# The last pair's hidden-activation quantisation products moved from GpSimd to the Vector engine in both FFN passes

A Trainium2 kernel in raw Bass, reviewed for correctness before it was run.

## The reference

~~~python
import numpy as np
import jax
import jax.numpy as jnp
def _softmax(x, axis=-1):
    return jax.nn.softmax(x, axis=axis)
def _gelu(x):
    return jax.nn.gelu(x, approximate=True)
def _silu(x):
    return jax.nn.silu(x)
def _sigmoid(x):
    return jax.nn.sigmoid(x)
def _layernorm(x, axis=-1, eps=1e-05):
    m = jnp.mean(x, axis=axis, keepdims=True)
    v = jnp.var(x, axis=axis, keepdims=True)
    return (x - m) / jnp.sqrt(v + eps)
def _scatter_add(tgt, idx, src, axis=0):
    return tgt.at[idx].add(src)
def _segment_sum(src, seg, n):
    return jax.ops.segment_sum(src, seg, n)
kernel_name = 'mk_macaron_d1_jaxref_r8_33ab12'
def setup_inputs(seed: int=0):
    np.random.seed(seed)
    _w = jnp.asarray
    def _L0_attn_setup():
        import jax, jax.numpy as jnp
        import numpy as np
        B, N, D = (4, 512, 128)
        EPS = 1e-05
        key = jax.random.key(seed)
        kx, kq, kk, kv, ka, kg, ko = jax.random.split(key, 7)
        s = D ** (-0.5)
        return {'x': jax.random.normal(kx, (B, N, D), dtype=jnp.float32), 'gamma': jnp.ones((D,), dtype=jnp.float32), 'wq': jax.random.normal(kq, (D, D), dtype=jnp.float32) * s, 'wk': jax.random.normal(kk, (D, D), dtype=jnp.float32) * s, 'wv': jax.random.normal(kv, (D, D), dtype=jnp.float32) * s, 'wa': jax.random.normal(ka, (D, 2 * D), dtype=jnp.float32) * s, 'wg': jax.random.normal(kg, (D, D), dtype=jnp.float32) * s, 'wo': jax.random.normal(ko, (D, D), dtype=jnp.float32) * s}
    _L0_attn_in = _L0_attn_setup()
    def _L0_ffn_setup():
        import jax, jax.numpy as jnp
        import numpy as np
        BLOCK = 16
        _GRID = jnp.array([0.0, 0.5, 1.0, 1.5, 2.0, 3.0, 4.0, 6.0], dtype=jnp.float32)
        _MID = jnp.array([0.25, 0.75, 1.25, 1.75, 2.5, 3.5, 5.0], dtype=jnp.float32)
        def fp4_quant_dequant(x):
            shape = x.shape
            xb = x.reshape(shape[:-1] + (shape[-1] // BLOCK, BLOCK))
            scale = jnp.max(jnp.abs(xb), axis=-1, keepdims=True) / 6.0
            scale = jnp.maximum(scale, jnp.float32(1e-12))
            xn = xb / scale
            idx = jnp.searchsorted(_MID, jnp.abs(xn))
            q = _GRID[idx] * jnp.sign(xn) * scale
            return q.reshape(shape)
        def fp4_linear(x, w):
            xq = fp4_quant_dequant(x)
            wq = fp4_quant_dequant(w)
            return jnp.einsum('bsk,nk->bsn', xq, wq)
        key = jax.random.key(seed)
        k1, k2, k3, k4 = jax.random.split(key, 4)
        H, I = (128, 352)
        x = jax.random.normal(k1, (4, 512, H), dtype=jnp.float32)
        w_gate = jax.random.normal(k2, (I, H), dtype=jnp.float32) * 0.02
        w_up = jax.random.normal(k3, (I, H), dtype=jnp.float32) * 0.02
        w_down = jax.random.normal(k4, (H, I), dtype=jnp.float32) * 0.02
        return {'x': x, 'w_gate': w_gate, 'w_up': w_up, 'w_down': w_down}
    _L0_ffn_in = _L0_ffn_setup()
    _d = {'L0_attn_x': _L0_attn_in['x'], 'L0_attn_gamma': _L0_attn_in['gamma'], 'L0_attn_wq': _L0_attn_in['wq'], 'L0_attn_wk': _L0_attn_in['wk'], 'L0_attn_wv': _L0_attn_in['wv'], 'L0_attn_wa': _L0_attn_in['wa'], 'L0_attn_wg': _L0_attn_in['wg'], 'L0_attn_wo': _L0_attn_in['wo'], 'L0_ffn_w_gate': _L0_ffn_in['w_gate'], 'L0_ffn_w_up': _L0_ffn_in['w_up'], 'L0_ffn_w_down': _L0_ffn_in['w_down']}
    _x0 = _d['L0_attn_x']
    _d['L0_attn_x'] = jax.random.normal(jax.random.fold_in(jax.random.key(seed), 1), (8, 256, 128), dtype=_x0.dtype)
    del _x0
    return _d
def reference(L0_attn_x, L0_attn_gamma, L0_attn_wq, L0_attn_wk, L0_attn_wv, L0_attn_wa, L0_attn_wg, L0_attn_wo, L0_ffn_w_gate, L0_ffn_w_up, L0_ffn_w_down):
    def _L0_attn_ref(x, gamma, wq, wk, wv, wa, wg, wo):
        import jax, jax.numpy as jnp
        import numpy as np
        B, N, D = (4, 512, 128)
        EPS = 1e-05
        dim = x.shape[-1]
        inv_norm = jax.lax.rsqrt(jnp.sum(jnp.square(x), axis=-1, keepdims=True) + EPS)
        xn = inv_norm * x * gamma * dim ** 0.5
        q = xn @ wq
        k = xn @ wk
        v = xn @ wv
        a = xn @ wa
        g = xn @ wg
        a_real, a_imag = jnp.split(a, 2, axis=-1)
        a_complex = jax.lax.complex(a_real, a_imag)
        magnitude = jax.nn.sigmoid(jnp.abs(a_complex))
        phase = jnp.angle(a_complex)
        a_complex = jax.lax.complex(magnitude * jnp.cos(phase), magnitude * jnp.sin(phase))
        kv_ = (k * v).astype(a_complex.dtype)
        def binary_operator(e_i, e_j):
            a_i, kv_i = e_i
            a_j, kv_j = e_j
            return (a_j * a_i, a_j * kv_i + kv_j)
        _, y = jax.lax.associative_scan(binary_operator, (a_complex, kv_), axis=1)
        y = q * jnp.real(y)
        y = y * jax.nn.silu(g)
        return y @ wo
    def _L0_ffn_ref(x, w_gate, w_up, w_down):
        import jax, jax.numpy as jnp
        import numpy as np
        BLOCK = 16
        _GRID = jnp.array([0.0, 0.5, 1.0, 1.5, 2.0, 3.0, 4.0, 6.0], dtype=jnp.float32)
        _MID = jnp.array([0.25, 0.75, 1.25, 1.75, 2.5, 3.5, 5.0], dtype=jnp.float32)
        def fp4_quant_dequant(x):
            shape = x.shape
            xb = x.reshape(shape[:-1] + (shape[-1] // BLOCK, BLOCK))
            scale = jnp.max(jnp.abs(xb), axis=-1, keepdims=True) / 6.0
            scale = jnp.maximum(scale, jnp.float32(1e-12))
            xn = xb / scale
            idx = jnp.searchsorted(_MID, jnp.abs(xn))
            q = _GRID[idx] * jnp.sign(xn) * scale
            return q.reshape(shape)
        def fp4_linear(x, w):
            xq = fp4_quant_dequant(x)
            wq = fp4_quant_dequant(w)
            return jnp.einsum('bsk,nk->bsn', xq, wq)
        gate = fp4_linear(x, w_gate)
        y = fp4_linear(x, w_up)
        h = jax.nn.silu(gate) * y
        return fp4_linear(h, w_down)
    x = L0_attn_x
    x = x + 0.5 * _L0_ffn_ref(_layernorm(x, axis=-1), L0_ffn_w_gate, L0_ffn_w_up, L0_ffn_w_down)
    x = x + _L0_attn_ref(_layernorm(x, axis=-1), L0_attn_gamma, L0_attn_wq, L0_attn_wk, L0_attn_wv, L0_attn_wa, L0_attn_wg, L0_attn_wo)
    x = x + 0.5 * _L0_ffn_ref(_layernorm(x, axis=-1), L0_ffn_w_gate, L0_ffn_w_up, L0_ffn_w_down)
    return x
_drawn_inputs = setup_inputs
def setup_inputs(seed=0):
    import zlib
    import numpy as np
    out = dict(_drawn_inputs(seed))
    spreads = {'L0_attn_gamma': (1.0, 0.2)}
    factors = {'L0_ffn_w_gate': 4.936, 'L0_ffn_w_up': 4.626, 'L0_ffn_w_down': 4.722}
    for name, (base, spread) in spreads.items():
        noise = np.random.default_rng([zlib.crc32(name.encode()), seed]).standard_normal(out[name].shape)
        drawn = base * np.exp(spread * noise) if base else spread * noise
        out[name] = jnp.asarray(drawn.astype(out[name].dtype))
    for name, factor in factors.items():
        out[name] = (out[name] * factor).astype(out[name].dtype)
    return out
~~~

## The kernel before

This version passed the check below.

Parts that the change does not touch are left out, as marked.

~~~python
from contextlib import ExitStack
import concourse.bass as bass
import numpy as np
from concourse import mybir
ALU = mybir.AluOpType
ACT = mybir.ActivationFunctionType
AX = mybir.AxisListType
F32 = mybir.dt.float32
BF16 = mybir.dt.bfloat16
P = 128
BANK = 512
BLOCK = 16
EPS = 1e-5
SIXTH = float(np.float32(1.0 / 6.0))
SCALE_MIN = 1e-12
TIE_DOWN = 1.0 + 2.0 ** -22
SQUARE_SCALE = float(2.0 ** 11 / np.sqrt(6.0))
MAGIC = float(2 ** 15 * round(4.0 / 3.0 * 2 ** 22 / 2 ** 15))
TO_INTEGER = float(1.5 * 2 ** 23)
TINY = 1e-18
def wait(eng, sem, value):
    if isinstance(value, int) and value <= 0:
        return
    eng.wait_ge(sem, value)
def macaron(nc, x, gamma, wq, wk, wv, wa, wg, wo, w_gate, w_up, w_down, out):
    B, N, D = x.shape
    I = w_gate.shape[0]
    assert D == P and N == 2 * P
    TILES = B * N // P
    PAIRS = TILES // 2
    XB = 2 * D // BLOCK
    HB = 2 * I // BLOCK
    PD = 2 * D
    PI = 2 * I
    CH = [(c, min(P, I - c)) for c in range(0, I, P)]
    NCH = len(CH)
    GU_COLS = 2 * NCH * D
    W_COLS = GU_COLS + I
    REST = CH[-1][1]
    LOADS = 4
    TL = TILES // LOADS
    CHUNK = BANK
    CHUNKS = B * N // CHUNK
    SEQS = CHUNK // N
    CHUNK_TILES = CHUNK // P
    x_v = x.rearrange("b (s p) d -> p (b s) d", p=P)
    out_v = out.rearrange("b (s p) d -> p (b s) d", p=P)
    with ExitStack() as ctx:
        def sb(name, shape, dt=F32):
            return ctx.enter_context(nc.sbuf_tensor(name, shape, dt))
        def sem(name):
            return ctx.enter_context(nc.semaphore(name))
        psum = ctx.enter_context(nc.psum_tensor("psum", [P, 8, BANK], F32))
# ... lines 54 to 91 left out
        silu = sb("silu", [P, 2, 2, I])
        hid = sb("hid", [P, 2, PI])
        h_amax = sb("h_amax", [P, 2, HB])
        h_nscale = sb("h_nscale", [P, 2, HB])
        h_inv = sb("h_inv", [P, 2, HB])
        h_val = sb("h_val", [P, 2, PI])
        h_sq = sb("h_sq", [P, 2, PI], BF16)
        h_round = sb("h_round", [P, 2, PI])
        h_fp4 = sb("h_fp4", [P, 2, PI])
        h_T = sb("h_T", [P, 2, 2, NCH, P])
        L = B * N
# ... lines 103 to 121 left out
        GATE, UP, XT, HT, DOWN = 0, 2, 4, 5, 7
        A_RI, A_QK, A_VG = (0, 3), (1, 5), (2, 6)
        A_XT = 4
        A_OUT = (5, 6, 7, 5)
# ... lines 126 to 152 left out
        w_ready = sem("w_ready")
        ht_pad = sem("ht_pad")
        stated = sem("stated")
        varied = sem("varied")
        pair_stated = [sem(f"pair_stated{t}") for t in range(2)]
        pair_varied = [sem(f"pair_varied{t}") for t in range(2)]
        norm_squared = sem("norm_squared")
        mean_turned = sem("mean_turned")
        norm_ready = sem("norm_ready")
        x_normed = sem("x_normed")
        x_amaxed = sem("x_amaxed")
        x_scaled = sem("x_scaled")
        x_inverse = sem("x_inverse")
        x_valued = sem("x_valued")
        x_squared = sem("x_squared")
        x_added = sem("x_added")
        x_rounded = sem("x_rounded")
        x_fp4ed = sem("x_fp4ed")
        x_turned = sem("x_turned")
        x_T_ready = sem("x_T_ready")
        gate_up = sem("gate_up")
        silu_ready = sem("silu_ready")
        hid_ready = sem("hid_ready")
        h_amaxed = sem("h_amaxed")
        h_scaled = sem("h_scaled")
        h_inverse = sem("h_inverse")
        h_valued = sem("h_valued")
        h_squared = sem("h_squared")
        h_added = sem("h_added")
        h_rounded = sem("h_rounded")
        h_fp4ed = sem("h_fp4ed")
        h_turned = sem("h_turned")
        h_T_ready = sem("h_T_ready")
        down_ready = sem("down_ready")
        ffn_added = sem("ffn_added")
        a_normed = sem("a_normed")
        a_turned = sem("a_turned")
        a_T_ready = sem("a_T_ready")
        projected = sem("projected")
        a_squared = sem("a_squared")
        real_ready = sem("real_ready")
        qk_copied = sem("qk_copied")
        gate_ready = sem("gate_ready")
        kv_ready = sem("kv_ready")
        side_ready = sem("side_ready")
        radius2_ready = sem("radius2_ready")
        q_gate_ready = sem("q_gate_ready")
        y_half_ready = sem("y_half_ready")
        radius_ready = sem("radius_ready")
        denom_ready = sem("denom_ready")
        log_ready = sem("log_ready")
        recip_ready = sem("recip_ready")
        product_ready = sem("product_ready")
        t0_ready = sem("t0_ready")
        tangent_ready = sem("tangent_ready")
        atan_ready = sem("atan_ready")
        tanh_ready = sem("tanh_ready")
        turn_ready = sem("turn_ready")
        coef_ready = sem("coef_ready")
        coef_cut = sem("coef_cut")
        angle_ready = sem("angle_ready")
        whole_ready = sem("whole_ready")
        frac_ready = sem("frac_ready")
        abs_ready = sem("abs_ready")
        cos_ready = sem("cos_ready")
        sin_ready = sem("sin_ready")
        kv_turned = sem("kv_turned")
        scanned = sem("scanned")
        sin_back = sem("sin_back")
        cos_back = sem("cos_back")
        y_sum = sem("y_sum")
        y_ready = sem("y_ready")
        attn_out = sem("attn_out")
        attn_added = sem("attn_added")
        def wait_apart(eng, sem, value):
            eng.wait_ge(consts, 1)
            eng.wait_ge(sem, value)
        def there(k):
            return not isinstance(k, int) or 0 <= k < PAIRS
        def steps(eng, first, step):
            for k in range(2):
                step(first + k, k, k)
            with eng.Fori((first + 2) // 2, (first + PAIRS - 2) // 2) as j:
                for s in range(2):
                    step(2 * j + s, 2 * j + (s - first), s)
            for k in range(PAIRS - 2, PAIRS + 2):
                step(first + k, k, k % 2)
        def blocks(ap, n):
            return ap.rearrange("p (b k) -> p b k", k=BLOCK)
        def spread(ap, n):
            return ap.unsqueeze(2).to_broadcast([P, n, BLOCK])
        def deferred(i):
            return isinstance(i, int) and i >= PAIRS - 2
        block = ctx.enter_context(nc.Block())
        @block.sync
        def _(sp):
            for n in range(LOADS):
                sp.dma_start(x_tok[:, n * TL:(n + 1) * TL, :], x_v[:, n * TL:(n + 1) * TL, :]).then_inc(x_in[n], 16)
                if n == 0:
                    sp.dma_start(w_raw[:, NCH * D:(2 * NCH - 1) * D].rearrange("p (c k) -> p c k", k=D),
                                 w_up[0:(NCH - 1) * P, :].rearrange("(c p) k -> p c k", p=P)).then_inc(w_in, 16)
                    sp.dma_start(w_raw[0:REST, (2 * NCH - 1) * D:2 * NCH * D], w_up[(NCH - 1) * P:I, :]).then_inc(w_in, 16)
            sp.dma_start(gamma_col[:, :], gamma.rearrange("(p o) -> p o", o=1)).then_inc(gamma_in, 16)
            for n, w in enumerate((wq, wk, wv, wg)):
                sp.dma_start(proj_raw[:, 2 + n, :], w).then_inc(proj_in, 16)
            sp.dma_start(proj_raw[:, 0:2, :], wa.rearrange("k (c n) -> k c n", c=2)).then_inc(proj_in, 16)
            sp.dma_start(wo_sb[:, :], wo).then_inc(proj_in, 16)
            with sp.Fori(0, PAIRS) as i:
                sp.wait_ge(ffn_added, PAIRS + 3 + i)
                sp.dma_start(out_v[:, bass.ds(2 * i, 2), :], x_tok[:, bass.ds(2 * i, 2), :]).then_inc(out_done, 16)
            sp.wait_ge(out_done, 16 * PAIRS)
        @block.tensor
        def _(pe):
            def turn_x(i, slot):
                pe.wait_ge(x_fp4ed, i + 1)
                wait(pe, x_T_ready, i)
                for t in range(2):
                    mm = nc.tensor.transpose(psum[:, XT, t * P:(t + 1) * P],
                                             x_fp4[:, slot, t * D:(t + 1) * D], ident[:, :])
                mm.then_inc(x_turned, 1)
            def gate_up_mm(i, slot, t):
                if t == 0:
                    pe.wait_ge(x_T_ready, i + 1)
                    wait(pe, hid_ready, i)
                nc.tensor.matmul(psum[:, GATE + t, 0:I], x_T[:, slot, t * P:(t + 1) * P], gate_T[:, :],
                                 start=True, stop=True)
                nc.tensor.matmul(psum[:, UP + t, 0:I], x_T[:, slot, t * P:(t + 1) * P], up_T[:, :],
                                 start=True, stop=True).then_inc(gate_up, 1)
            def turn_h(i, slot):
                pe.wait_ge(h_fp4ed, i + 1)
                pe.wait_ge(h_T_ready, i + 1)
                for t in range(2):
                    for c, (at, n) in enumerate(CH):
                        mm = nc.tensor.transpose(psum[0:n, HT + t, c * P:(c + 1) * P],
                                                 h_fp4[:, slot, t * I + at:t * I + at + n], ident[:, :])
                mm.then_inc(h_turned, 1)
            def down_mm(i, slot):
                pe.wait_ge(h_T_ready, i + 2)
                pe.wait_ge(ffn_added, i + 2)
                for t in range(2):
                    for c, (at, n) in enumerate(CH):
                        mm = nc.tensor.matmul(psum[:, DOWN, t * D:(t + 1) * D],
                                              h_T[0:n, slot, t, c, :], down_T[0:n, c, :],
                                              start=(c == 0), stop=(c == NCH - 1))
                mm.then_inc(down_ready, 1)
            def ffn(first):
                def step(i, k, slot):
                    if there(k + 1):
                        turn_x(i + 1, 1 - slot)
                    if there(k - 2):
                        turn_h(i - 2, slot)
                    if there(k + 1):
                        gate_up_mm(i + 1, 1 - slot, 0)
                    if there(k - 2):
                        down_mm(i - 2, slot)
                    if there(k + 1):
                        gate_up_mm(i + 1, 1 - slot, 1)
                    if first > 0 and isinstance(k, int) and k == 1:
                        pe.wait_ge(attn_added, CHUNKS)
                    if first == 0 and isinstance(k, int) and k == PAIRS - 2:
                        turn_a(0, 0)
                    if first == 0 and isinstance(k, int) and k == PAIRS - 1:
                        pe.wait_ge(proj_ready, 1)
                        project(0, 0)
                    if first == 0 and isinstance(k, int) and k == PAIRS:
                        turn_a(1, 1)
                turn_x(first, 0)
                if first == 0:
                    pe.wait_ge(w_ready, 2)
                else:
                    pe.wait_ge(kv_ready, PAIRS)
                    pe.wait_ge(q_gate_ready, PAIRS)
                for t in range(2):
                    gate_up_mm(first, 0, t)
                if first == 0:
                    turn_down_weights()
                    pe.wait_ge(w_ready, 4)
                    pe.wait_ge(ht_pad, 1)
                else:
                    project_out(2)
                    project_out(3)
                steps(pe, first, step)
            def turn_down_weights():
                pe.wait_ge(w_fp4ed, 2)
                for c, (at, n) in enumerate(CH):
                    mm = nc.tensor.transpose(psum[0:n, DOWN, c * P:(c + 1) * P],
                                             w_raw[:, GU_COLS + at:GU_COLS + at + n], ident[:, :])
                mm.then_inc(w_turned, 1)
            def turn_a(i, slot):
                pe.wait_ge(a_normed, 2 * i + 2)
                wait(pe, a_T_ready, i)
                for t in range(2):
                    at = (2 * i + t) * D
                    mm = nc.tensor.transpose(psum[:, A_XT, t * P:(t + 1) * P], a_norm[:, at:at + D], ident[:, :])
                mm.then_inc(a_turned, 1)
            def project(i, slot):
# ... lines 349 to 355 left out
                for bank, half, w in ((A_RI, 0, 0), (A_RI, 1, 1), (A_QK, 0, 2), (A_QK, 1, 3), (A_VG, 0, 4), (A_VG, 1, 5)):
                    mm = nc.tensor.matmul(psum[:, bank[slot], half * N:(half + 1) * N], proj_w[:, w, :],
                                          a_T[:, slot, :], start=True, stop=True)
                mm.then_inc(projected, 1)
            def project_out(c):
                pe.wait_ge(y_ready, c + 1)
                wait(pe, attn_added, c - 2)
                for t in range(CHUNK_TILES):
                    at = c * CHUNK + t * P
                    mm = nc.tensor.matmul(psum[:, A_OUT[c], t * D:(t + 1) * D], y_out[:, at:at + P], wo_sb[:, :],
                                          start=True, stop=True)
                mm.then_inc(attn_out, 1)
            pe.wait_ge(ident_ready, 1)
            pe.wait_ge(w_fp4ed, 1)
            for m in range(2):
                for c, (at, n) in enumerate(CH):
                    mm = nc.tensor.transpose(psum[:, GATE + m, at:at + n],
                                             w_raw[0:n, (m * NCH + c) * D:(m * NCH + c + 1) * D], ident[0:n, 0:n])
                mm.then_inc(w_turned, 1)
# ... lines 375 to 388 left out
        def _(act):
# ... lines 390 to 407 left out
                nc.scalar.activation(gate[:, slot, :], psum[:, A_VG[slot], N:2 * N], ACT.Silu).then_inc(gate_ready, 1)
            def take(i, slot):
                act.wait_ge(projected, i + 1)
                wait(act, kv_ready, i - 1)
                wait(act, q_gate_ready, i - 1)
                wait(act, radius2_ready, i - 1)
                nc.scalar.copy(qk[:, slot, :, :].rearrange("p h n -> p (h n)"), psum[:, A_QK[slot], :]).then_inc(qk_copied, 1)
                nc.scalar.activation(a_sq[:, slot, :, :].rearrange("p h n -> p (h n)"), psum[:, A_RI[slot], :],
                                     ACT.Square).then_inc(a_squared, 1)
                if not deferred(i):
                    silu_of_gate(slot)
            def norm_x(i, k, slot, first):
                if slot == 0:
                    wait_apart(act, norm_ready, k + 2 if first == 0 else k + 2 + 2 * (CHUNKS + PAIRS))
                for t in range(2):
                    at = bass.ds(2 * k + t, 1)
                    nc.scalar.activation(x_norm[:, slot, t * D:(t + 1) * D], x_tok[:, at, :].rearrange("p a b -> p (a b)"),
                                         ACT.Identity, scale=norm_scale[:, at], bias=norm_shift[:, at]
                                         ).then_inc(x_normed, 1)
            def square_x(i, slot):
                act.wait_ge(x_valued, i + 1)
                nc.scalar.activation(x_sq[:, slot, :], x_val[:, slot, :], ACT.Square,
                                     scale=SQUARE_SCALE).then_inc(x_squared, 1)
            def copy_x(i, slot):
                act.wait_ge(x_turned, i + 1)
                wait(act, gate_up, 2 * i - 2)
                nc.scalar.copy(x_T[:, slot, :], xT_ps).then_inc(x_T_ready, 1)
            def silu_gate(i, slot):
                act.wait_ge(gate_up, 2 * i + 2)
                nc.scalar.activation(silu[:, slot, :, :], gate_ps, ACT.Silu).then_inc(silu_ready, 1)
            def square_h(i, slot):
                act.wait_ge(h_valued, i + 1)
                nc.scalar.activation(h_sq[:, slot, :], h_val[:, slot, :], ACT.Square,
                                     scale=SQUARE_SCALE).then_inc(h_squared, 1)
            def copy_h(i, slot):
                act.wait_ge(h_turned, i + 3)
                act.wait_ge(down_ready, i + 1)
                nc.scalar.copy(h_T[:, slot, :, :, :].rearrange("p t c k -> p t (c k)"), hT_ps).then_inc(h_T_ready, 1)
            def ffn(first):
                def step(i, k, slot):
                    if there(k + 2):
                        norm_x(i + 2, k + 2, slot, first)
                    if there(k + 1):
                        copy_x(i + 1, 1 - slot)
                    if there(k - 1):
                        square_h(i - 1, 1 - slot)
                    if there(k - 2):
                        copy_h(i - 2, slot)
                    if there(k + 2):
                        square_x(i + 2, slot)
                    if there(k + 1):
                        silu_gate(i + 1, 1 - slot)
                    if first == 0 and isinstance(k, int) and k == PAIRS - 2:
                        copy_a(0, 0)
                    if first == 0 and isinstance(k, int) and k == PAIRS:
                        take(0, 0)
                        copy_a(1, 1)
                norm_x(first, 0, 0, first)
                norm_x(first + 1, 1, 1, first)
                if first == 0:
                    square_weights(1, 0, GU_COLS)
                square_x(first, 0)
                square_x(first + 1, 1)
# ... lines 471 to 526 left out
                nc.scalar.activation(cosine[:, at], turns[:, at], ACT.Abs).then_inc(abs_ready, 1)
                nc.scalar.activation(sine[:, at], turns[:, at], ACT.Sin, scale=float(2 * np.pi)).then_inc(sin_ready, 1)
                act.wait_ge(abs_ready, c + 1)
                nc.scalar.activation(cosine[:, at], cosine[:, at], ACT.Sin, scale=float(-2 * np.pi),
                                     bias=half_pi[:, 0:1]).then_inc(cos_ready, 1)
            ffn(PAIRS)
        @block.gpsimd
        def _(pool):
            def layer_norm_scale(c, first):
                n = CHUNK_TILES
                at = slice(c * n, (c + 1) * n)
                count = c + 1 if first == 0 else CHUNKS + PAIRS + c + 1
                turned = c + 1 if first == 0 else CHUNKS + c + 1
                pool.wait_ge(varied, turned * n)
                nc.gpsimd.tensor_scalar(norm_sq[:, at], mean_var[:, at, 1], EPS, None, ALU.add).then_inc(norm_squared, 1)
                nc.gpsimd.tensor_scalar(norm_shift[:, at], mean_var[:, at, 0], -1.0, None, ALU.mult).then_inc(mean_turned, 1)
                pool.wait_ge(norm_squared, count)
                nc.gpsimd.tensor_tensor(norm_scale[:, at], norm_sq[:, at], minus_half[:, 0:n], ALU.pow).then_inc(norm_ready, 1)
                pool.wait_ge(mean_turned, turned)
                pool.wait_ge(norm_ready, 2 * count - 1)
                nc.gpsimd.tensor_tensor(norm_shift[:, at], norm_shift[:, at], norm_scale[:, at], ALU.mult
                                        ).then_inc(norm_ready, 1)
            def value_x(i, slot):
                pool.wait_ge(x_inverse, i + 1)
                nc.gpsimd.tensor_tensor(blocks(x_val[:, slot, :], XB), blocks(x_norm[:, slot, :], XB),
                                        spread(x_inv[:, slot, :], XB), ALU.mult).then_inc(x_valued, 1)
            def fp4_x(i, slot):
                pool.wait_ge(x_rounded, i + 1)
                wait(pool, x_turned, i - 1)
                nc.gpsimd.tensor_tensor(blocks(x_fp4[:, slot, :], XB), blocks(x_round[:, slot, :], XB),
                                        spread(x_nscale[:, slot, :], XB), ALU.mult).then_inc(x_fp4ed, 1)
            def value_h(i, slot):
                pool.wait_ge(h_inverse, i + 1)
                nc.gpsimd.tensor_tensor(blocks(h_val[:, slot, :], HB), blocks(hid[:, slot, :], HB),
                                        spread(h_inv[:, slot, :], HB), ALU.mult).then_inc(h_valued, 1)
            def fp4_h(i, slot):
                pool.wait_ge(h_rounded, i + 1)
                pool.wait_ge(h_turned, i + 1)
                nc.gpsimd.tensor_tensor(blocks(h_fp4[:, slot, :], HB), blocks(h_round[:, slot, :], HB),
                                        spread(h_nscale[:, slot, :], HB), ALU.mult).then_inc(h_fp4ed, 1)
            def attn_norm_scale(i, slot, varied):
                at = bass.ds(2 * i, 2)
                wait_apart(pool, pair_varied[0], varied)
                wait_apart(pool, pair_varied[1], varied)
                nc.gpsimd.tensor_scalar(pair_sq[:, slot, :], pair_mean_var[:, slot, :, 1], D + EPS, EPS * EPS,
                                        ALU.mult, ALU.add).then_inc(norm_squared, 1)
                nc.gpsimd.tensor_copy(mean[:, at], pair_mean_var[:, slot, :, 0]).then_inc(norm_ready, 1)
                pool.wait_ge(norm_squared, i + (CHUNKS + 1))
                nc.gpsimd.tensor_tensor(norm_scale[:, at], pair_sq[:, slot, :], minus_half[:, 0:2], ALU.pow
                                        ).then_inc(norm_ready, 1)
            def ffn(first):
                def step(i, k, slot):
                    if there(k + 2):
                        value_x(i + 2, slot)
                    if there(k):
                        value_h(i, slot)
                    if there(k + 2):
                        fp4_x(i + 2, slot)
                    if there(k - 1):
                        fp4_h(i - 1, 1 - slot)
                    if there(k - 2) and first == 0:
                        attn_norm_scale(i - 2, slot, i + 1)
                    if first > 0 and isinstance(k, int) and k < 2:
                        layer_norm_scale(2 + k, PAIRS)
                for s in range(2):
                    value_x(first + s, s)
                if first > 0:
                    layer_norm_scale(1, PAIRS)
                for s in range(2):
                    fp4_x(first + s, s)
                if first == 0:
                    for c in range(1, CHUNKS):
                        layer_norm_scale(c, 0)
                    pool.wait_ge(gamma_in, 16)
                    nc.gpsimd.tensor_scalar(gamma_s[:, :], gamma_col[:, :], float(np.float32(np.sqrt(D))), None, ALU.mult
                                            ).then_inc(gamma_ready, 1)
                steps(pool, first, step)
            nc.gpsimd.memset(warm[:, :], 0.0).then_inc(warm_zero, 1)
            nc.gpsimd.memset(ident[:, :], 0.0).then_inc(ident_zero, 1)
            nc.gpsimd.memset(minus_half[:, :], -0.5).then_inc(consts, 1)
            nc.gpsimd.memset(half_pi[:, :], float(np.pi / 2)).then_inc(consts, 1)
            nc.gpsimd.memset(tiny[:, :], TINY).then_inc(consts, 1)
            nc.gpsimd.memset(zeros[:, :], 0.0).then_inc(consts, 1)
            pool.wait_ge(ident_zero, 1)
            nc.gpsimd.affine_select(out=ident[:, :], in_=ident[:, :], compare_op=ALU.not_equal, fill=1.0,
                                    base=0, pattern=[[-1, P]], channel_multiplier=1).then_inc(ident_ready, 1)
            pool.wait_ge(consts, 1)
            layer_norm_scale(0, 0)
            ffn(0)
            def square_sum(i, slot):
                at = bass.ds(i * N, N)
                pool.wait_ge(a_squared, i + 1)
                nc.gpsimd.tensor_tensor(radius[:, at], a_sq[:, slot, 0, :], a_sq[:, slot, 1, :], ALU.add
                                        ).then_inc(radius2_ready, 1)
            def gate_q(i, slot):
                at = bass.ds(i * N, N)
                pool.wait_ge(qk_copied, i + 1)
                pool.wait_ge(gate_ready, i + 1)
                nc.gpsimd.tensor_tensor(q_gate[:, at], qk[:, slot, 0, :], gate[:, slot, :], ALU.mult
                                        ).then_inc(q_gate_ready, 1)
            with pool.Fori(0, PAIRS // 2 - 1) as j:
                i = 2 * j
                for s in range(2):
# ... lines 630 to 633 left out
            for c in range(CHUNKS):
                at = bass.ds(c * CHUNK, CHUNK)
                pool.wait_ge(recip_ready, c + 1)
                pool.wait_ge(y_half_ready, 2 * c + 2)
                nc.gpsimd.tensor_tensor(y_half[:, at], y_half[:, at], recip[:, at], ALU.mult).then_inc(t0_ready, 1)
            for c in range(CHUNKS):
                at = bass.ds(c * CHUNK, CHUNK)
                pool.wait_ge(atan_ready, c + 1)
                nc.gpsimd.tensor_scalar(turns[:, at], turns[:, at], float(1.0 / np.pi), 0.0, ALU.mult, ALU.add
                                        ).then_inc(turn_ready, 1)
            gate_q(PAIRS - 2, 0)
            gate_q(PAIRS - 1, 1)
            def turn_kv(c):
                at = bass.ds(c * CHUNK, CHUNK)
                pool.wait_ge(sin_ready, c + 1)
                nc.gpsimd.tensor_tensor(y_half[:, at], kv[:, at], sine[:, at], ALU.mult).then_inc(kv_turned, 1)
                pool.wait_ge(cos_ready, c + 1)
                nc.gpsimd.tensor_tensor(denom[:, at], kv[:, at], cosine[:, at], ALU.mult).then_inc(kv_turned, 1)
            def sine_back(c):
                at = bass.ds(c * CHUNK, CHUNK)
                pool.wait_ge(scanned, 2 * c + 1)
                nc.gpsimd.tensor_tensor(y_half[:, at], sine[:, at], tangent[:, at], ALU.mult).then_inc(sin_back, 1)
            turn_kv(0)
            for c in range(CHUNKS):
# ... lines 658 to 664 left out
        def _(dve):
            dve.sem_inc(h_T_ready, 1)
            dve.sem_inc(pair_stated[0], 2)
            dve.sem_inc(pair_stated[1], 2)
            dve.sem_inc(pair_varied[0], 2)
            dve.sem_inc(pair_varied[1], 2)
            dve.sem_inc(ffn_added, 2)
            dve.sem_inc(down_ready, 2)
            dve.sem_inc(h_turned, 2)
            nc.vector.memset(psum[REST:P, HT:HT + 2, (NCH - 1) * P:NCH * P], 0.0).then_inc(ht_pad, 1)
            nc.vector.memset(w_raw[REST:P, (NCH - 1) * D:NCH * D], 0.0).then_inc(w_pad, 1)
# ... lines 676 to 683 left out
            def normed(out, t):
                at = bass.ds(t, 1)
                return nc.vector.tensor_scalar(out, x_tok[:, at, :].rearrange("p a b -> p (a b)"),
                                               mean[:, at], norm_scale[:, at], ALU.subtract, ALU.mult)
            def block_amax(amax, src, n):
                return nc.vector.tensor_reduce(amax, blocks(src, n), AX.X, ALU.max, apply_absolute_value=True)
            def block_scale(amax, nscale, inv, scaled):
                nc.vector.tensor_scalar(nscale, amax, -SIXTH, -SCALE_MIN, ALU.mult, ALU.min).then_inc(scaled, 1)
                nc.vector.tensor_scalar(inv, amax, SIXTH * TIE_DOWN, SCALE_MIN * TIE_DOWN, ALU.mult, ALU.max
                                        ).then_inc(scaled, 1)
            def round_add(out, sq, val):
                return nc.vector.scalar_tensor_tensor(out=out, in0=sq, scalar=MAGIC, in1=val, op0=ALU.add, op1=ALU.add)
            def round_subtract(out, sq):
                return nc.vector.scalar_tensor_tensor(out=out, in0=sq, scalar=MAGIC, in1=out, op0=ALU.add, op1=ALU.subtract)
            def amax_x(i, slot):
                dve.wait_ge(x_normed, 2 * i + 2)
# ... lines 700 to 713 left out
            def hidden(i, slot):
                dve.wait_ge(silu_ready, i + 1)
                nc.vector.tensor_tensor(hid[:, slot, :].rearrange("p (t n) -> p t n", t=2), silu[:, slot, :, :], up_ps,
                                        ALU.mult).then_inc(hid_ready, 1)
            def amax_h(i, slot):
                dve.wait_ge(hid_ready, i + 1)
                block_amax(h_amax[:, slot, :], hid[:, slot, :], HB).then_inc(h_amaxed, 1)
            def scale_h(i, slot):
                dve.wait_ge(h_amaxed, i + 1)
                wait(dve, h_fp4ed, i - 1)
                block_scale(h_amax[:, slot, :], h_nscale[:, slot, :], h_inv[:, slot, :], h_scaled)
            def invert_h(i, slot):
                dve.wait_ge(h_scaled, 2 * i + 2)
                nc.vector.reciprocal(h_inv[:, slot, :], h_inv[:, slot, :]).then_inc(h_inverse, 1)
            def add_h(i, slot):
                dve.wait_ge(h_squared, i + 1)
                round_add(h_round[:, slot, :], h_sq[:, slot, :], h_val[:, slot, :]).then_inc(h_added, 1)
            def subtract_h(i, slot):
                dve.wait_ge(h_added, i + 1)
                round_subtract(h_round[:, slot, :], h_sq[:, slot, :]).then_inc(h_rounded, 1)
            def ffn(first):
                def leave(i, k):
                    at = x_tok[:, bass.ds(2 * k, 2), :]
                    dve.wait_ge(down_ready, i + 3)
                    nc.vector.scalar_tensor_tensor(out=at, in0=down_ps.rearrange("p (t d) -> p t d", t=2),
                                                   scalar=0.5, in1=at, op0=ALU.mult, op1=ALU.add).then_inc(ffn_added, 1)
                def attn_stats(k, slot):
                    wait_apart(dve, ffn_added, k + 3)
                    for t in range(2):
                        nc.vector.bn_stats(stats[:, t, :], x_tok[:, bass.ds(2 * k + t, 1), :].rearrange("p a b -> p (a b)")
                                           ).then_inc(pair_stated[t], 1)
                    for t in range(2):
                        wait_apart(dve, pair_stated[t], k + 3)
                        nc.vector.bn_aggr(pair_mean_var[:, slot, t, :], stats[:, t, :]).then_inc(pair_varied[t], 1)
                def step(i, k, slot):
                    if there(k):
                        hidden(i, slot)
                    if there(k + 2):
                        amax_x(i + 2, slot)
                    if there(k):
                        amax_h(i, slot)
                    if there(k + 2):
                        scale_x(i + 2, slot)
                    if there(k):
                        scale_h(i, slot)
                    if there(k + 2):
                        invert_x(i + 2, slot)
                    if there(k):
                        invert_h(i, slot)
                    if first > 0 and isinstance(k, int) and k == 0:
                        add_attn(2)
                    if there(k - 1):
                        add_h(i - 1, 1 - slot)
                    if there(k + 2):
                        add_x(i + 2, slot)
                        subtract_x(i + 2, slot)
                    if there(k - 1):
                        subtract_h(i - 1, 1 - slot)
                    if first == 0 and isinstance(k, int) and k == PAIRS:
                        for n in range(1, PAIRS - 2):
                            norm_a(n)
                    if there(k - 2):
                        leave(i - 2, k - 2)
                    if there(k - 2) and first == 0:
                        attn_stats(k - 2, slot)
                    if first > 0 and isinstance(k, int) and k == 1:
                        add_attn(3)
                    if first == 0 and isinstance(k, int) and k == PAIRS - 2:
                        norm_a(0)
                    if first == 0 and isinstance(k, int) and k == PAIRS:
                        from_psum(0, 0)
                steps(dve, first, step)
            def weights(n, a, b):
                ba, bb = a // BLOCK, b // BLOCK
                w, amax, nscale, inv = w_raw[:, a:b], w_amax[:, ba:bb], w_nscale[:, ba:bb], w_inv[:, ba:bb]
                def w_amax_scale():
                    block_amax(amax, w, bb - ba).then_inc(w_amaxed, 1)
                    dve.wait_ge(w_amaxed, n)
                    block_scale(amax, nscale, inv, w_scaled)
                    dve.wait_ge(w_scaled, 2 * n)
                    nc.vector.reciprocal(inv, inv).then_inc(w_inverse, 1)
                def w_value():
                    dve.wait_ge(w_inverse, n)
                    nc.vector.tensor_tensor(blocks(w, bb - ba), blocks(w, bb - ba), spread(inv, bb - ba), ALU.mult
                                            ).then_inc(w_valued, 1)
                def w_add():
                    dve.wait_ge(w_squared, n)
                    round_add(w_round[:, a:b], w_sq[:, a:b], w).then_inc(w_added, 1)
                def w_subtract():
                    dve.wait_ge(w_added, n)
                    round_subtract(w_round[:, a:b], w_sq[:, a:b]).then_inc(w_rounded, 1)
                def w_fp4():
                    dve.wait_ge(w_rounded, n)
                    nc.vector.tensor_tensor(blocks(w, bb - ba), blocks(w_round[:, a:b], bb - ba), spread(nscale, bb - ba),
                                            ALU.mult).then_inc(w_fp4ed, 1)
                return w_amax_scale, w_value, w_add, w_subtract, w_fp4
            def x_values(i):
                for stage in (amax_x, scale_x, invert_x):
# ... lines 812 to 822 left out
            def from_psum(i, slot):
# ... lines 824 to 832 left out
                if deferred(i):
                    dve.wait_ge(qk_copied, i + 1)
                else:
                    dve.wait_ge(gate_ready, i + 1)
                nc.vector.tensor_tensor(kv[:, at], qk[:, slot, 1, :], psum[:, A_VG[slot], 0:N], ALU.mult
# ... lines 838 to 949 left out
_INS = ["L0_attn_x", "L0_attn_gamma", "L0_attn_wq", "L0_attn_wk", "L0_attn_wv", "L0_attn_wa", "L0_attn_wg", "L0_attn_wo",
        "L0_ffn_w_gate", "L0_ffn_w_up", "L0_ffn_w_down"]
_OUTS = [((8, 256, 128), "float32")]
def kernel(**inputs):
# ... lines 954 to 959 left out
    for name in _INS:
        a = _np.ascontiguousarray(inputs[name])
        arrays[f"in_{name}_dram"] = a
        args.append(nc.dram_tensor(f"in_{name}_dram", a.shape, _mybir.dt.from_np(a.dtype), kind="ExternalInput").ap())
    for i, (shape, dtype) in enumerate(_OUTS):
        dt = _mybir.dt.from_np(_np.dtype(dtype))
        args.append(nc.dram_tensor(f"out_{i}_dram", shape, dt, kind="ExternalOutput").ap())
    macaron(nc, *args)
    r = _run(nc, [arrays], core_ids=[0])
    return r.results[0]["out_0_dram"]
~~~

## The change

In each FFN pass the pipeline drains through its last pair, where the GpSimd products `value_h` and `fp4_h` lie on the critical path. The change computes both products on the faster Vector engine for that pair only, and leaves the other pairs on GpSimd. Two new semaphores, `last_valued` and `last_fp4ed`, carry the hand-over to ScalarE and TensorE. GpSimd then adds one to `h_valued` and `h_fp4ed`, so that the running counts used by the second pass stay in step.

~~~diff
--- before.py
+++ after.py
@@ -180,8 +180,10 @@
         h_squared = sem("h_squared")
         h_added = sem("h_added")
         h_rounded = sem("h_rounded")
         h_fp4ed = sem("h_fp4ed")
+        last_valued = sem("last_valued")
+        last_fp4ed = sem("last_fp4ed")
         h_turned = sem("h_turned")
         h_T_ready = sem("h_T_ready")
         down_ready = sem("down_ready")
         ffn_added = sem("ffn_added")
@@ -242,8 +244,19 @@
         def spread(ap, n):
             return ap.unsqueeze(2).to_broadcast([P, n, BLOCK])
         def deferred(i):
             return isinstance(i, int) and i >= PAIRS - 2
+        def last(i):
+            return isinstance(i, int) and i % PAIRS == PAIRS - 1
+        def value_h(eng, tensor, i, slot, valued):
+            eng.wait_ge(h_inverse, i + 1)
+            tensor.tensor_tensor(blocks(h_val[:, slot, :], HB), blocks(hid[:, slot, :], HB),
+                                 spread(h_inv[:, slot, :], HB), ALU.mult).then_inc(valued, 1)
+        def fp4_h(eng, tensor, i, slot, fp4ed):
+            eng.wait_ge(h_rounded, i + 1)
+            eng.wait_ge(h_turned, i + 1)
+            tensor.tensor_tensor(blocks(h_fp4[:, slot, :], HB), blocks(h_round[:, slot, :], HB),
+                                 spread(h_nscale[:, slot, :], HB), ALU.mult).then_inc(fp4ed, 1)
         block = ctx.enter_context(nc.Block())
         @block.sync
         def _(sp):
             for n in range(LOADS):
@@ -278,9 +291,12 @@
                                  start=True, stop=True)
                 nc.tensor.matmul(psum[:, UP + t, 0:I], x_T[:, slot, t * P:(t + 1) * P], up_T[:, :],
                                  start=True, stop=True).then_inc(gate_up, 1)
             def turn_h(i, slot):
-                pe.wait_ge(h_fp4ed, i + 1)
+                if last(i):
+                    pe.wait_ge(last_fp4ed, i // PAIRS + 1)
+                else:
+                    pe.wait_ge(h_fp4ed, i + 1)
                 pe.wait_ge(h_T_ready, i + 1)
                 for t in range(2):
                     for c, (at, n) in enumerate(CH):
                         mm = nc.tensor.transpose(psum[0:n, HT + t, c * P:(c + 1) * P],
@@ -435,9 +451,12 @@
             def silu_gate(i, slot):
                 act.wait_ge(gate_up, 2 * i + 2)
                 nc.scalar.activation(silu[:, slot, :, :], gate_ps, ACT.Silu).then_inc(silu_ready, 1)
             def square_h(i, slot):
-                act.wait_ge(h_valued, i + 1)
+                if last(i):
+                    act.wait_ge(last_valued, i // PAIRS + 1)
+                else:
+                    act.wait_ge(h_valued, i + 1)
                 nc.scalar.activation(h_sq[:, slot, :], h_val[:, slot, :], ACT.Square,
                                      scale=SQUARE_SCALE).then_inc(h_squared, 1)
             def copy_h(i, slot):
                 act.wait_ge(h_turned, i + 3)
@@ -554,17 +573,8 @@
                 pool.wait_ge(x_rounded, i + 1)
                 wait(pool, x_turned, i - 1)
                 nc.gpsimd.tensor_tensor(blocks(x_fp4[:, slot, :], XB), blocks(x_round[:, slot, :], XB),
                                         spread(x_nscale[:, slot, :], XB), ALU.mult).then_inc(x_fp4ed, 1)
-            def value_h(i, slot):
-                pool.wait_ge(h_inverse, i + 1)
-                nc.gpsimd.tensor_tensor(blocks(h_val[:, slot, :], HB), blocks(hid[:, slot, :], HB),
-                                        spread(h_inv[:, slot, :], HB), ALU.mult).then_inc(h_valued, 1)
-            def fp4_h(i, slot):
-                pool.wait_ge(h_rounded, i + 1)
-                pool.wait_ge(h_turned, i + 1)
-                nc.gpsimd.tensor_tensor(blocks(h_fp4[:, slot, :], HB), blocks(h_round[:, slot, :], HB),
-                                        spread(h_nscale[:, slot, :], HB), ALU.mult).then_inc(h_fp4ed, 1)
             def attn_norm_scale(i, slot, varied):
                 at = bass.ds(2 * i, 2)
                 wait_apart(pool, pair_varied[0], varied)
                 wait_apart(pool, pair_varied[1], varied)
@@ -577,14 +587,18 @@
             def ffn(first):
                 def step(i, k, slot):
                     if there(k + 2):
                         value_x(i + 2, slot)
-                    if there(k):
-                        value_h(i, slot)
+                    if there(k) and not last(i):
+                        value_h(pool, nc.gpsimd, i, slot, h_valued)
                     if there(k + 2):
                         fp4_x(i + 2, slot)
-                    if there(k - 1):
-                        fp4_h(i - 1, 1 - slot)
+                    if there(k - 1) and not last(i - 1):
+                        fp4_h(pool, nc.gpsimd, i - 1, 1 - slot, h_fp4ed)
+                    if last(i - 1):
+                        pool.wait_ge(last_fp4ed, i // PAIRS)
+                        pool.sem_inc(h_valued, 1)
+                        pool.sem_inc(h_fp4ed, 1)
                     if there(k - 2) and first == 0:
                         attn_norm_scale(i - 2, slot, i + 1)
                     if first > 0 and isinstance(k, int) and k < 2:
                         layer_norm_scale(2 + k, PAIRS)
@@ -759,8 +773,10 @@
                     if there(k + 2):
                         invert_x(i + 2, slot)
                     if there(k):
                         invert_h(i, slot)
+                    if last(i):
+                        value_h(dve, nc.vector, i, slot, last_valued)
                     if first > 0 and isinstance(k, int) and k == 0:
                         add_attn(2)
                     if there(k - 1):
                         add_h(i - 1, 1 - slot)
@@ -768,8 +784,10 @@
                         add_x(i + 2, slot)
                         subtract_x(i + 2, slot)
                     if there(k - 1):
                         subtract_h(i - 1, 1 - slot)
+                    if last(i - 1):
+                        fp4_h(dve, nc.vector, i - 1, 1 - slot, last_fp4ed)
                     if first == 0 and isinstance(k, int) and k == PAIRS:
                         for n in range(1, PAIRS - 2):
                             norm_a(n)
                     if there(k - 2):
~~~

## The check

The check is the build for the chip, then a run in the instruction-level simulator with its race detector on. The run must end, and the outputs must be finite and agree with the reference within bounds. The ways it can end:

A. it passes
B. a data race: two accesses to the same memory (SBUF, PSUM or DRAM) that nothing orders, a PSUM bank conflict among them
C. a semaphore race: a wait that different increments can meet, or an increment or clear that is not ordered with a wait and can change what the wait sees
D. deadlock or hang: instructions wait on each other for ever, whether the build finds the cycle, the simulator stops, or the run times out
E. NaN or inf turns up in an output or on the way
F. wrong values: finite, but they differ from the reference by more than the check allows
G. a read of memory that was never written or still holds another tile's data, or an access out of bounds
H. the build refuses the kernel: no space, an operand or instruction that the hardware rules do not allow, or a check of the builder such as low-precision accumulation
I. the chip stops the program with an error

## The review, before the run

Sizes: B=8, N=256 and D=128 give TILES=16 and PAIRS=8. The pairs are i=0..7 in the first pass and i=8..15 in the second. `steps` calls `step` with Python integers for k=0, 1 and 6..9, and with loop values in between. `last(i)` is therefore meant to hold only at 7 and 15.

**Least trusted: the unguarded `if last(i - 1):` in the Vector and GpSimd `step`.** The old call was guarded by `there(k - 1)`; the new ones are not. At first=0, k=0 the argument is -1, and in Python `-1 % 8 == 7`, so `last(-1)` is true. At first=8, k=0 the argument is 7, which is also true. Both blocks therefore run twice per pass, once at k=0 and once at k=8.

**Vector, first pass, k=0.** The call is `fp4_h(dve, nc.vector, -1, 1, last_fp4ed)`.
- Its waits are `h_rounded >= 0` and `h_turned >= 0`, which hold nothing back.
- It reads `h_round[:, 1, :]` and `h_nscale[:, 1, :]`. Slot 1 of these is first written by `scale_h(1, 1)` in step 1 and `add_h(1, 1)` in step 2.
- No visible line writes either slot earlier, so both operands are never-written memory, which the simulator holds as NaN. The product would go into `h_fp4[:, 1, :]`.
- This happens right after `subtract_x(2, 0)`, very early in the run.

**GpSimd, first pass, k=0.** `pool.wait_ge(last_fp4ed, 0)` passes at once, and both `sem_inc` calls fire.
- `h_fp4ed` becomes 1 before `fp4_h(0)` is issued in GpSimd step 1. `turn_h(0)` waits for `h_fp4ed >= 1` and `h_T_ready >= 1`, and the latter is preset by `dve.sem_inc(h_T_ready, 1)`. After `turn_x(3)` TensorE may read `h_fp4` slot 0 while GpSimd is still writing it. This is a data race.
- `h_valued` is also one ahead, so `square_h(1)`'s wait for 2 is met after `value_h(0)` alone.
- `h_valued` now receives increments from `value_h(0)` and from a bare `sem_inc` with no wait on that product between them. A semaphore-race report is possible.

**`last_fp4ed` counts.** The Vector engine increments it at i-1 = -1, 7, 7 and 15, four times instead of two. `turn_h(7)` waits for 1, which the spurious first increment already meets, and `turn_h(15)` waits for 2, met by the real one at 7. Neither waits for its own product.

**Second pass, k=0.** `fp4_h(7)` is repeated from finished data, and GpSimd adds one more to both counts. They are then two ahead for the rest of the run.

**Checked and found safe:**
- `value_h` on the Vector engine uses `last(i)` with i = first+k, which is true only at k=7. `last_valued` reaches 1 and 2, as ScalarE expects.
- Reuse of `h_val` slot 1 at pair 7: `add_h(5)` on the Vector engine has already waited for `square_h(5)`.
- Shapes and broadcasts: the Vector engine already runs the same `blocks`/`spread` product in `w_value`. All operands are fp32 in SBUF and start at partition 0.
- Numerics: the same fp32 multiplies on another engine.
- No PSUM bank or DMA is added.
- No wait lacks its increments; counts run ahead, so a hang is unlikely.

**Which failure comes first.** The Vector read of unwritten slot 1 precedes the TensorE race by about one pipeline step. A NaN might be what gets reported. A refusal of a zero-valued wait at build time is a small possibility; the existing `wait` helper skips such waits.

Chances: A 2%, B 16%, C 14%, D 2%, E 25%, F 1%, G 37%, H 2%, I 1%.

Forecast: G

## The result

The version read memory that it had not written, or went out of bounds.

~~~text
RuntimeError: Attempt to read data for sbuf tensor h_round (id: 51) accessed memory that's uninitialized
~~~

## The repair

A later version passed the same check. Against the failing version:

~~~diff
--- before.py
+++ after.py
@@ -240,19 +240,19 @@
             for k in range(PAIRS - 2, PAIRS + 2):
                 step(first + k, k, k % 2)
         def blocks(ap, n):
             return ap.rearrange("p (b k) -> p b k", k=BLOCK)
         def spread(ap, n):
             return ap.unsqueeze(2).to_broadcast([P, n, BLOCK])
         def deferred(i):
             return isinstance(i, int) and i >= PAIRS - 2
         def last(i):
-            return isinstance(i, int) and i % PAIRS == PAIRS - 1
+            return isinstance(i, int) and i == 2 * PAIRS - 1
         def value_h(eng, tensor, i, slot, valued):
             eng.wait_ge(h_inverse, i + 1)
             tensor.tensor_tensor(blocks(h_val[:, slot, :], HB), blocks(hid[:, slot, :], HB),
                                  spread(h_inv[:, slot, :], HB), ALU.mult).then_inc(valued, 1)
         def fp4_h(eng, tensor, i, slot, fp4ed):
             eng.wait_ge(h_rounded, i + 1)
             eng.wait_ge(h_turned, i + 1)
             tensor.tensor_tensor(blocks(h_fp4[:, slot, :], HB), blocks(h_round[:, slot, :], HB),
                                  spread(h_nscale[:, slot, :], HB), ALU.mult).then_inc(fp4ed, 1)
@@ -287,19 +287,19 @@
                 if t == 0:
                     pe.wait_ge(x_T_ready, i + 1)
                     wait(pe, hid_ready, i)
                 nc.tensor.matmul(psum[:, GATE + t, 0:I], x_T[:, slot, t * P:(t + 1) * P], gate_T[:, :],
                                  start=True, stop=True)
                 nc.tensor.matmul(psum[:, UP + t, 0:I], x_T[:, slot, t * P:(t + 1) * P], up_T[:, :],
                                  start=True, stop=True).then_inc(gate_up, 1)
             def turn_h(i, slot):
                 if last(i):
-                    pe.wait_ge(last_fp4ed, i // PAIRS + 1)
+                    pe.wait_ge(last_fp4ed, 1)
                 else:
                     pe.wait_ge(h_fp4ed, i + 1)
                 pe.wait_ge(h_T_ready, i + 1)
                 for t in range(2):
                     for c, (at, n) in enumerate(CH):
                         mm = nc.tensor.transpose(psum[0:n, HT + t, c * P:(c + 1) * P],
                                                  h_fp4[:, slot, t * I + at:t * I + at + n], ident[:, :])
                 mm.then_inc(h_turned, 1)
             def down_mm(i, slot):
@@ -447,19 +447,19 @@
             def copy_x(i, slot):
                 act.wait_ge(x_turned, i + 1)
                 wait(act, gate_up, 2 * i - 2)
                 nc.scalar.copy(x_T[:, slot, :], xT_ps).then_inc(x_T_ready, 1)
             def silu_gate(i, slot):
                 act.wait_ge(gate_up, 2 * i + 2)
                 nc.scalar.activation(silu[:, slot, :, :], gate_ps, ACT.Silu).then_inc(silu_ready, 1)
             def square_h(i, slot):
                 if last(i):
-                    act.wait_ge(last_valued, i // PAIRS + 1)
+                    act.wait_ge(last_valued, 1)
                 else:
                     act.wait_ge(h_valued, i + 1)
                 nc.scalar.activation(h_sq[:, slot, :], h_val[:, slot, :], ACT.Square,
                                      scale=SQUARE_SCALE).then_inc(h_squared, 1)
             def copy_h(i, slot):
                 act.wait_ge(h_turned, i + 3)
                 act.wait_ge(down_ready, i + 1)
                 nc.scalar.copy(h_T[:, slot, :, :, :].rearrange("p t c k -> p t (c k)"), hT_ps).then_inc(h_T_ready, 1)
             def ffn(first):
@@ -588,22 +588,18 @@
                 def step(i, k, slot):
                     if there(k + 2):
                         value_x(i + 2, slot)
                     if there(k) and not last(i):
                         value_h(pool, nc.gpsimd, i, slot, h_valued)
                     if there(k + 2):
                         fp4_x(i + 2, slot)
                     if there(k - 1) and not last(i - 1):
                         fp4_h(pool, nc.gpsimd, i - 1, 1 - slot, h_fp4ed)
-                    if last(i - 1):
-                        pool.wait_ge(last_fp4ed, i // PAIRS)
-                        pool.sem_inc(h_valued, 1)
-                        pool.sem_inc(h_fp4ed, 1)
                     if there(k - 2) and first == 0:
                         attn_norm_scale(i - 2, slot, i + 1)
                     if first > 0 and isinstance(k, int) and k < 2:
                         layer_norm_scale(2 + k, PAIRS)
                 for s in range(2):
                     value_x(first + s, s)
                 if first > 0:
                     layer_norm_scale(1, PAIRS)
                 for s in range(2):
@@ -779,19 +775,19 @@
                     if first > 0 and isinstance(k, int) and k == 0:
                         add_attn(2)
                     if there(k - 1):
                         add_h(i - 1, 1 - slot)
                     if there(k + 2):
                         add_x(i + 2, slot)
                         subtract_x(i + 2, slot)
                     if there(k - 1):
                         subtract_h(i - 1, 1 - slot)
-                    if last(i - 1):
+                    if there(k - 1) and last(i - 1):
                         fp4_h(dve, nc.vector, i - 1, 1 - slot, last_fp4ed)
                     if first == 0 and isinstance(k, int) and k == PAIRS:
                         for n in range(1, PAIRS - 2):
                             norm_a(n)
                     if there(k - 2):
                         leave(i - 2, k - 2)
                     if there(k - 2) and first == 0:
                         attn_stats(k - 2, slot)
                     if first > 0 and isinstance(k, int) and k == 1:
~~~

## Which parts matter

Each of these was run through the same check:

- the repair without its part at lines 788 to 788 (from `if last(i - 1):`) of the failing version: passed the check
- only the part of the repair at lines 249 to 249 (from `return isinstance(i, int) and i % PAIRS == PAIRS - 1`) of the failing version: deadlocked ("DeadlockException: Deadlock detected! / simulate(): machine quiescent with 8 timeline(s) still parked — deadlock: /   core 0 I-1091: parked on SemWait { wait: SyncWait { sync_type: semaphore, id: 158, ant_name: Some("last_valued"), wait_mode: sem_ge_imm, wait_value: Some(2), wait_reg: None }, receive_overhead_ns: 8 }")
- only the part of the repair at lines 788 to 788 (from `if last(i - 1):`) of the failing version: failed with a data race ("RaceCondition: Single-core race (core 0) / READ(h_fp4) without proper synchronization with prior op WRITE(h_fp4) which is Pool instruction #40, but this READ is only synchronized with Pool instructions through #39. / Prior Instruction I-1172 :  PL TensorTensor wait:S[h_turned]>=1 out=[dt.float32@h_fp4_set:[[1408, 128], [1, 704]]] in=[dt.float32@h_round_set:[[1408, 128], [1, 704]], dt.float32@h_nscale_set:[[88, 128], [1, 44], [0, 16]]] op=AluOpType.mult  update:S[h_fp4ed]++1")
- the repair without its part at lines 249 to 249 (from `return isinstance(i, int) and i % PAIRS == PAIRS - 1`) of the failing version: deadlocked ("DeadlockException: Deadlock detected! / simulate(): machine quiescent with 19 timeline(s) still parked — deadlock: /   core 0 I-1418: parked on SemWait { wait: SyncWait { sync_type: semaphore, id: 139, ant_name: Some("x_inverse"), wait_mode: sem_ge_imm, wait_value: Some(12), wait_reg: None }, receive_overhead_ns: 35 }")
- the repair without its part at lines 296 to 296 (from `pe.wait_ge(last_fp4ed, i // PAIRS + 1)`) of the failing version: deadlocked ("DeadlockException: Deadlock detected! / simulate(): machine quiescent with 6 timeline(s) still parked — deadlock: /   core 0 I-1096: parked on SemWait { wait: SyncWait { sync_type: semaphore, id: 160, ant_name: Some("h_turned"), wait_mode: sem_ge_imm, wait_value: Some(18), wait_reg: None }, receive_overhead_ns: 4 }")
- the repair without its part at lines 456 to 456 (from `act.wait_ge(last_valued, i // PAIRS + 1)`) of the failing version: deadlocked ("DeadlockException: Deadlock detected! / simulate(): machine quiescent with 8 timeline(s) still parked — deadlock: /   core 0 I-1091: parked on SemWait { wait: SyncWait { sync_type: semaphore, id: 158, ant_name: Some("last_valued"), wait_mode: sem_ge_imm, wait_value: Some(2), wait_reg: None }, receive_overhead_ns: 8 }")

## Why

**The cause.** `def last(i)` returns `isinstance(i, int) and i % PAIRS == PAIRS - 1`. The new `fp4_h` call in the Vector `step` and the new block of increments in the GpSimd `step` are guarded only by `if last(i - 1):`, without the `there(k - 1)` that the old call had.

PAIRS is 8. `steps` first calls `step(first + k, k, k)` with k=0, so in the first pass i is 0 and `last(-1)` is asked. In Python `-1 % 8` is 7, so the answer is true.

**How the message comes about.** In that first Vector step, `add_h` and `subtract_h` are skipped because `there(-1)` is false. The step then reaches `fp4_h(dve, nc.vector, i - 1, 1 - slot, last_fp4ed)` with pair -1 and slot 1. Its waits are `h_rounded >= 0` and `h_turned >= 0`, which hold nothing back.

It reads `h_round[:, 1, :]`. The Vector engine first writes that slot in `add_h(1, 1)`, at k=2. The simulator reports "sbuf tensor h_round (id: 51) accessed memory that's uninitialized".

**A second fault behind it.** The GpSimd block has the same missing guard. At k=0 of the first pass it waits for `last_fp4ed >= 0` and adds one to `h_valued` and `h_fp4ed`.

The run with only line 788 repaired shows this. The uninitialised read is gone and a race on `h_fp4` appears. The earlier operation there is a GpSimd product waiting for `h_turned >= 1`. As `fp4_h` waits for i + 1, that is `fp4_h(0)`. The early increment already meets `turn_h(0)`'s wait for `h_fp4ed >= 1`. The message does not print the reader, but `turn_h` is the only visible reader of `h_fp4`.

**What the repair does.** `last` becomes `i == 2 * PAIRS - 1`, which is 15 only. Neither -1 nor 7 qualifies, so both k=0 calls disappear in both passes. This line removes both faults, but alone it deadlocked. `there(k - 1) and` at line 788 is then redundant, and the repair without it passed.

Pair 7 now stays on GpSimd, so `last_valued` and `last_fp4ed` each get one increment in the whole run. The remaining parts follow from that:
- With line 249 alone, `square_h(15)` still waits for 15 // 8 + 1 = 2 on `last_valued` and parks. Leaving out line 456 gives the same message.
- Without line 296, `turn_h(15)` waits for `last_fp4ed >= 2`. Later, ScalarE's `copy_h(15)` parks on `h_turned >= 18`, which only `turn_h(15)` could supply.
- The deleted GpSimd block would run after pair 15 and wait for 16 // 8 = 2, which never comes. Leaving out that deletion alone was not run.

**Why line 249 cannot be left out.** With the old `last` and the block deleted, GpSimd skips pair 7 and `h_fp4ed` ends the first pass at 7. At k=1 of the second pass:
- The Vector order is `scale_h(9)`, then `invert_x(11)`. `scale_h(9)` waits for `h_fp4ed >= 8`.
- The GpSimd order is `value_x(11)`, then `fp4_h(8)`. `value_x(11)` waits for `x_inverse >= 12`.

Each engine waits for a later line of the other, which agrees with the printed wait value 12. The bodies of `scale_x` and `invert_x` are left out above, so this cycle rests on the visible order.

**Cure or silence.** The cause is removed, not hidden. The price is that the first pass's last pair goes back to GpSimd. Restoring `there(k - 1)` in both blocks, with the modulo and the counts kept, might have saved both passes: not run.

## On a chip

By the code, GpSimd's `fp4_h(1)` overwrites the slot of the uninitialised product after a wait on the Vector engine, so with correct counts that product would not be read. The early increments would be a real hazard: `turn_h(0)` could read `h_fp4` too soon, `turn_h(1)`'s wait for `h_fp4ed >= 2` is met after `fp4_h(0)` alone, so it could read the uninitialised product, and `turn_h(15)`'s wait for `last_fp4ed >= 2` is met before its own product. This rests on the code and on the simulator's race report for the line-788 run; no run on a chip is shown.

## The review in hindsight

The review named the cause and the letter. The deciding step was putting the first trip's value into the new predicate: "in Python `-1 % 8 == 7`, so `last(-1)` is true". It then followed the call to `h_round[:, 1, :]` and checked that slot 1 is first written in later steps.

The second suspicion was also borne out. It said that `h_fp4ed` runs one ahead before `fp4_h(0)` and that TensorE may read slot 0 too soon; the run with only line 788 repaired reported a race on `h_fp4` against that GpSimd product. Ranking the read before the race was right as well. The miscount of `last_fp4ed` (increments at -1, 7, 7 and 15) follows from the code, but no run isolates it.

## What to carry to other kernels

When a pipelined step gains a special case for one trip, evaluate the predicate at the prologue's indices, negative ones included: Python's modulo turns -1 into the last index. Keep the range guard of the call that is being replaced, and check every engine that got a copy of it; here repairing one copy only exposed a race from the other. When a special case is narrowed, recount each semaphore it increments against every absolute wait value, since both runs that left one such wait (line 296 or line 456) at its old count deadlocked.
